# A change to a kernel

A Trainium2 kernel in raw Bass. Each change is traced through the code before it is run; then its result is given, and at the end why.

## The inputs

From the reference program:

~~~python
kernel_name = 'mk_decoder_postln_d1_seqx_r8_1a0ea6'
~~~

The reference program's inputs, by name, type and shape:

~~~text
x: float32 [32, 128, 128]
ctx_1024: float32 [32, 128, 128]
L0_attn_Wq: float32 [128, 128]
L0_attn_Wk: float32 [128, 128]
L0_attn_Wv: float32 [128, 128]
L0_xattn_igate_w: float32 [8, 384]
L0_xattn_igate_b: float32 [8]
L0_xattn_fgate_w: float32 [8, 384]
L0_xattn_fgate_b: float32 [8]
L0_xattn_out_w: float32 [128]
L0_ffn_W_A: float32 [8, 64, 128]
L0_ffn_W_B: float32 [8, 256, 64]
L0_ffn_W_up: float32 [8, 256, 128]
L0_ffn_W_down: float32 [8, 128, 256]
~~~

## The kernel

This version passes the check below. Parts that the changes do not touch are left out, as marked.

~~~python
from contextlib import ExitStack
import concourse.bass as bass
from concourse import mybir
ALU = mybir.AluOpType
ACT = mybir.ActivationFunctionType
F32 = mybir.dt.float32
F32R = mybir.dt.float32r
BF16 = mybir.dt.bfloat16
AX_X = mybir.AxisListType.X
NORM_EPS = 1e-5
GATE_EPS = 1e-6
MASKED = 1e30
class Stage:
    def __init__(self, sem, per):
        self.sem, self.per = sem, per
    def at(self, g, k=None):
        k = self.per if k is None else k
        return g.j * (2 * self.per) + (g.off * self.per + k)
    def at_parity(self, g):
        return g.j * self.per + (g.off // 2 + 1) * self.per
class Group:
    def __init__(self, j, off):
        self.j, self.off = j, off
    def back(self, n):
        return Group(self.j, self.off - n)
    def number(self):
        return self.j * 2 + self.off
    def first(self, n):
        return isinstance(self.j, int) and self.number() < n
def decoder_kernel(nc, x, ctx_in, wq, wk, wv, igate_w, igate_b, fgate_w, fgate_b, out_w,
                   w_a, w_b, w_up, w_down, out):
    B, S, D = x.shape
    H = igate_b.shape[0]
    DH = D // H
    E, R, _ = w_a.shape
    F = w_up.shape[1]
    FB = F // 128
    G = 4
    N = G * S
    GROUPS = B // G
    HG = 4
    HALVES = G * H // HG
    AC = E * R // 128
    VW = 2 * DH + 1
    GH = G * H
# ... lines 46 to 49 left out
    with ExitStack() as ctx:
        def sb(name, shape, dt=F32):
            return ctx.enter_context(nc.sbuf_tensor(name, shape, dt))
        def psum(name, shape, dt=F32):
            return ctx.enter_context(nc.psum_tensor(name, shape, dt))
        def sem(name):
            return ctx.enter_context(nc.semaphore(name))
        def stage(name, per=1):
            return Stage(sem(name), per)
        psG = [psum(f"psG{i}", [128, N]) for i in range(2)]
        psU = [psum(f"psU{i}", [128, N]) for i in range(2)]
# ... lines 61 to 63 left out
        psC = psum("psC", [128, 512])
        ident = sb("ident", [128, 128])
        identb = sb("identb", [128, 128], BF16)
        future = sb("future", [128, HG, 128], BF16)
        headmask = sb("headmask", [128, H])
        restart = sb("restart", [128, G, E])
        epsilon = sb("epsilon", [128, G])
        minushalf = sb("minushalf", [128, GH])
        plushalf = sb("plushalf", [128, GH])
        ones = sb("ones", [GH, 128])
        y_out = sb("y_out", [S, G, D])
        wq_n, wk_n, wv_n = (y_out[:, i, :] for i in range(3))
        gate_n = sb("gate_n", [2 * H, 3 * D])
        gbias = sb("gbias", [2 * GH, 1])
# ... lines 78 to 155 left out
        acc = [sb(f"acc{i}", [S, G, D]) for i in range(2)]
        x2hi = [sb(f"x2hi{i}", [D, G, S], F32R) for i in range(2)]
        x2lo = [sb(f"x2lo{i}", [D, G, S], F32R) for i in range(2)]
        hidsq = [sb(f"hidsq{i}", [S, E * R]) for i in range(2)]
        sc2 = sb("sc2", [S, G, E])
        score = sb("score", [S, G, E])
        top8 = sb("top8", [S, G, 8])
        is1 = sb("is1", [S, G])
        lim = sb("lim", [S, G])
        above = sb("above", [S, G, E])
        equal = sb("equal", [S, G, E])
        rank = sb("rank", [S, G, E])
        inlim = sb("inlim", [S, G, E])
        chosen2 = sb("chosen2", [S, G, E])
        chosen = sb("chosen", [S, G, E])
        sdiff = sb("sdiff", [S, G, E])
        sexp = sb("sexp", [S, G, E])
        wexp = sb("wexp", [S, G, E])
        wden = sb("wden", [S, G])
        winv = sb("winv", [S, G])
        wtok = [sb(f"wtok{i}", [S, G, E]) for i in range(2)]
        tanh = [sb(f"tanh{i}", [128, N]) for i in range(2)]
        silu2 = [sb(f"silu2{i}", [128, N]) for i in range(2)]
        hid = [[sb(f"hid{i}{f}", [128, N]) for f in range(FB)] for i in range(2)]
        bn6c = sb("bn6c", [S, G, 6])
        mv3 = sb("mv3", [S, G, 2])
        var3 = sb("var3", [S, G])
        rstd3 = sb("rstd3", [S, G])
        w_loaded = sem("w_loaded")
        e_loaded = sem("e_loaded")
        const_step = sem("const_step")
        const_ready = sem("const_ready")
        prep_ps = sem("prep_ps")
        prep_out = sem("prep_out")
        prep_hi = sem("prep_hi")
# ... lines 191 to 220 left out
        res2_out, bn2_out, mv2_out = stage("res2_out", G), stage("bn2_out", G), stage("mv2_out", G)
        var2_out, rstd2_out, x2_out = stage("var2_out"), stage("rstd2_out"), stage("x2_out")
        x2T_ps, x2hi_out, x2lo_out = stage("x2T_ps"), stage("x2hi_out"), stage("x2lo_out")
        hid_ps, hidsq_out = stage("hid_ps", G), stage("hidsq_out", G)
        sc2_out, score_out = stage("sc2_out", G), stage("score_out")
        top_out, is1_out, lim_out = stage("top_out"), stage("is1_out"), stage("lim_out")
        eq_out, rank_out, inlim_out = stage("eq_out"), stage("rank_out"), stage("inlim_out")
        ch2_out, sel_out, sdiff_out = stage("ch2_out"), stage("sel_out"), stage("sdiff_out")
        sexp_out, wexp_out, wden_out = stage("sexp_out"), stage("wexp_out"), stage("wden_out")
        winv_out, wtok_out = stage("winv_out"), stage("wtok_out")
        g_ps, u2_ps = stage("g_ps", E * FB), stage("u2_ps", E * FB)
        tanh_out, silu_out, hid_out = stage("tanh_out", E * FB), stage("silu_out", E * FB), stage("hid_out", E * FB)
        y_ps, acc_out = stage("y_ps", E), stage("acc_out", E)
        bn3_out, mv3_out, var3_out = stage("bn3_out"), stage("mv3_out"), stage("var3_out")
        rstd3_out, y_ready = stage("rstd3_out"), stage("y_ready")
        stored = stage("stored", 16)
        UP_BANKS = B_BANKS = E * FB // 4
        GW_BANKS = E // 2
        NAMES = ["small"] + [("wbT", i) for i in range(B_BANKS)] + [("gw", i) for i in range(GW_BANKS)]
        NAMES += [("up", i) for i in range(UP_BANKS)] + ["wa"] + [("down", i) for i in range(UP_BANKS)]
        PREP = list(enumerate(NAMES))
        SPLITS = [i for i in NAMES if i == "wa" or i[0] in ("gw", "up")]
        prep_banks = [psG[0], psG[1], psU[0], psU[1]]
        def prep_bank(n):
            return prep_banks[n % 4]
        def expert_steps():
            for e in range(E):
                yield "gu", e, 0
                if e:
                    yield "down", e - 1
                yield "gu", e, 1
                if e == 0:
                    yield "router",
            yield "down", E - 1
            yield "stats",
        AB = [("xT", 1), ("zv", 1), ("logits", 2), ("pT", 2), ("att", 1), ("x1", 2), ("x1T", 1),
              ("gates", 1), ("scan", 2), ("am", 1)]
        for k in range(HALVES + 1):
            AB += [(("half", k), 0)]
            if k and k % 2 == 0:
                AB += [(("norm", k // 2 - 1), 0 if k < HALVES else 2)]
            if k >= 3 and k % 2 == 1:
                AB += [(("head", k // 2 - 1), 0)]
        AB += [(("head", G - 1), 1), ("x2", 2), ("x2T", 1)]
        AB += [(("hidden", b), b % 2) for b in range(G)]
        AB += [("scores", 2)]
        def both_stages():
            experts = list(expert_steps())
            def take(n):
                while experts and (n > 0 or experts[0][0] == "router"):
                    n -= experts[0][0] in ("gu", "down")
                    yield "C", experts.pop(0)
            yield "C", ("finish",)
            for step, n in AB:
                yield "AB", step
                yield from take(n)
            while experts:
                yield "C", experts.pop(0)
        def whole_program(eng, prep, ab, c):
            def both(g):
                for part, step in both_stages():
                    if part == "AB":
                        ab(Group(g.j, g.off + 1), step)
                    elif step[0] != "finish":
                        c(g, step)
                    elif not g.first(1):
                        c(g.back(1), step)
            todo = list(PREP)
            for n, (step, _) in enumerate(AB):
                for item in todo[:2]:
                    prep(item)
                del todo[:2]
                ab(Group(0, 0), step)
            for item in todo:
                prep(item)
            both(Group(0, 0))
            with eng.Fori(0, (GROUPS - 2) // 2) as j:
                both(Group(j, 1))
                both(Group(j, 2))
            c(Group(0, GROUPS - 2), ("finish",))
            for step in expert_steps():
                c(Group(0, GROUPS - 1), step)
            c(Group(0, GROUPS - 1), ("finish",))
        def plain_wait(eng):
            eng.wait_ge(const_ready, 1)
        def spread_heads(eng, half):
            heads = slice(half * HG, (half + 1) * HG)
            return eng.tensor_tensor(amaxd[:, heads, :],
                                     amax2[:].bitcast(F32).unsqueeze(1).to_broadcast([2 * GH, HG, S]),
                                     head_rows[:, heads].unsqueeze(2).to_broadcast([2 * GH, HG, S]), ALU.mult)
        block = ctx.enter_context(nc.Block())
        @block.sync
        def _(sp):
            def load(g):
                p = g.off % 2
                if not g.first(2):
                    sp.wait_ge(res1_out.sem, res1_out.at(g.back(2)))
                    sp.wait_ge(cT_ps.sem, cT_ps.at(g.back(2)))
                    sp.wait_ge(vc_out.sem, vc_out.at(g.back(2)))
                i = g.number()
                src_x = x_g[i] if isinstance(i, int) else x_g[bass.ds(i, 1)].rearrange("g n b e -> (g n) b e")
                src_c = c_g[i] if isinstance(i, int) else c_g[bass.ds(i, 1)].rearrange("g n b e -> (g n) b e")
                sp.dma_start(xin[p][:], src_x).then_inc(x_loaded[p].sem, 16)
                sp.dma_start(cin[p][:], src_c).then_inc(c_loaded[p].sem, 16)
            def store(g):
                p = g.off % 2
                i = g.number()
                dst = o_g[i] if isinstance(i, int) else o_g[bass.ds(i, 1)].rearrange("g n b e -> (g n) b e")
                sp.wait_ge(y_ready.sem, y_ready.at(g))
                sp.dma_start(dst, y_out[:]).then_inc(stored.sem, 16)
            load(Group(0, 0))
            for t, src in ((wq_n, wq), (wk_n, wk), (wv_n, wv)):
                sp.dma_start(t, src).then_inc(w_loaded, 16)
            sp.dma_start(gate_n[0:H, :], igate_w).then_inc(w_loaded, 16)
            sp.dma_start(gate_n[H:2 * H, :], fgate_w).then_inc(w_loaded, 16)
            for b in range(G):
                sp.dma_start(gbias[b * H:(b + 1) * H, :], igate_b.rearrange("(h a) -> h a", a=1)).then_inc(w_loaded, 16)
                sp.dma_start(gbias[GH + b * H:GH + (b + 1) * H, :],
                             fgate_b.rearrange("(h a) -> h a", a=1)).then_inc(w_loaded, 16)
            sp.dma_start(outw[:], out_w.rearrange("(a d) -> a d", a=1).to_broadcast([128, D])).then_inc(w_loaded, 16)
            sp.dma_start(wb_n[:], w_b.rearrange("e (k f) r -> f e k r", f=128)).then_inc(e_loaded, 16)
            sp.dma_start(wup_n[:], w_up.rearrange("e (k f) h -> f e k h", f=128)).then_inc(e_loaded, 16)
            sp.dma_start(wa_r[:], w_a.rearrange("e r h -> r e h")).then_inc(e_loaded, 16)
            sp.dma_start(wa_n[:], w_a.rearrange("(c a) r h -> (a r) c h", a=2)).then_inc(e_loaded, 16)
            sp.dma_start(wdn_n[:], w_down.rearrange("e h (k f) -> h e k f", f=128)).then_inc(e_loaded, 16)
            load(Group(0, 1))
            load(Group(0, 2))
            store(Group(0, 0))
            with sp.Fori(0, (GROUPS - 4) // 2) as j:
                load(Group(j, 3))
                store(Group(j, 1))
                load(Group(j, 4))
                store(Group(j, 2))
            load(Group(0, GROUPS - 1))
            for i in range(GROUPS - 3, GROUPS):
                store(Group(0, i))
            sp.wait_ge(stored.sem, stored.at(Group(0, GROUPS - 1)))
        W_DMAS = 3 + 2 + 2 * G + 1
        E_DMAS = 5
        @block.gpsimd
        def _(pool):
            steps = [0]
            def done(ins):
                steps[0] += 1
                ins.then_inc(const_step, 1)
                pool.wait_ge(const_step, steps[0])
            done(pool.memset(ident[:], 0.0))
            done(pool.affine_select(out=ident[:], in_=ident[:], pattern=[[-1, 128]], base=0,
                                    channel_multiplier=1, compare_op=ALU.not_equal, fill=1.0))
            done(pool.tensor_copy(identb[:], ident[:]))
            done(pool.memset(ones[:], 1.0))
            done(pool.memset(epsilon[:], NORM_EPS))
            done(pool.memset(minushalf[:], -0.5))
            done(pool.memset(plushalf[:], 0.5))
            done(pool.memset(future[:], 0.0))
            done(pool.affine_select(out=future[:], in_=future[:], pattern=[[0, HG], [1, 128]], base=0,
                                    channel_multiplier=-1, compare_op=ALU.is_ge, fill=MASKED))
            done(pool.memset(headmask[:], 1.0))
            done(pool.affine_select(out=headmask[:], in_=headmask[:], pattern=[[-DH, H]], base=0,
                                    channel_multiplier=1, compare_op=ALU.is_ge, fill=0.0))
# ... lines 381 to 397 left out
            def rstd(g, mv, var, out_, mv_stage, var_stage, out_stage, readers):
                pool.wait_ge(mv_stage.sem, mv_stage.at(g))
                if not g.first(1):
                    pool.wait_ge(readers.sem, readers.at(g.back(1)))
                pool.tensor_tensor(var[:], mv[:, :, 1], epsilon[:, 0:G], ALU.add).then_inc(var_stage.sem, 1)
                pool.wait_ge(var_stage.sem, var_stage.at(g))
                pool.tensor_tensor(out_[:], var[:], minushalf[:, 0:G], ALU.pow).then_inc(out_stage.sem, 1)
            def mask_heads(b):
                pool.tensor_tensor(kmask[:, b % 2, :, :], cT[:, b, :].unsqueeze(1).to_broadcast([D, H, S]),
                                   headmask[:].unsqueeze(2).to_broadcast([D, H, S]),
                                   ALU.mult).then_inc(kmask_out.sem, 1)
            def ab(g, step):
                p = g.off % 2
                if step == "pT":
# ... lines 412 to 414 left out
                    pool.tensor_tensor(vaug[:, :, 0:DH], cin[p][:].rearrange("t b (h d) -> t (b h) d", d=DH),
                                       vmean[:].unsqueeze(2).to_broadcast([S, GH, DH]),
                                       ALU.subtract).then_inc(vc_out.sem, 1)
                    pool.wait_ge(vc_out.sem, vc_out.at(g))
                    for b in range(G):
# ... lines 420 to 448 left out
                elif step == "scores":
                    pool.wait_ge(sc2_out.sem, sc2_out.at(g))
                    if not g.first(1):
                        pool.wait_ge(sdiff_out.sem, sdiff_out.at(g.back(1)))
                    pool.tensor_tensor(score[:].rearrange("p g e -> p (g e)"), sc2[:].rearrange("p g e -> p (g e)"),
                                       plushalf[:], ALU.pow).then_inc(score_out.sem, 1)
            def c(g, step):
                if step[0] == "stats":
                    rstd(g, mv3, var3, rstd3, mv3_out, var3_out, rstd3_out, y_ready)
            whole_program(pool, lambda item: None, ab, c)
        @block.tensor
        def _(pe):
            pe.wait_ge(const_ready, 1)
            pe.wait_ge(w_loaded, 16 * W_DMAS)
            def prep(numbered):
                n, item = numbered
# ... lines 465 to 494 left out
            def split_product(out_, w_hi, w_lo, x_hi, x_lo):
                pe.matmul(out_, w_lo, x_hi, start=True, stop=False)
                pe.matmul(out_, w_hi, x_lo, start=False, stop=False)
                return pe.matmul(out_, w_hi, x_hi, start=False, stop=True)
# ... lines 499 to 616 left out
            def c(g, step):
                p = g.off % 2
                xh, xl = (t[p][:].rearrange("e b s -> e (b s)") for t in (x2hi, x2lo))
                if step[0] == "gu":
                    e, f = step[1], step[2]
                    n = e * FB + f
                    if n == 0:
                        pe.wait_ge(x2lo_out.sem, x2lo_out.at(g))
                        pe.wait_ge(x2hi_out.sem, x2hi_out.at(g))
                    cols = slice(f * 128, (f + 1) * 128)
                    if e:
                        pe.wait_ge(silu_out.sem, silu_out.at(g, n - 1))
                    elif not g.first(1):
                        pe.wait_ge(silu_out.sem, silu_out.at(g.back(1)))
                    split_product(psG[f][:], gw_hi[:, e, cols], gw_lo[:, e, cols], xh, xl).then_inc(g_ps.sem, 1)
                    if e:
                        pe.wait_ge(hid_out.sem, hid_out.at(g, n - 1))
                    elif not g.first(1):
                        pe.wait_ge(hid_out.sem, hid_out.at(g.back(1)))
                    split_product(psU[f][:], uw_hi[:, e, cols], uw_lo[:, e, cols], xh, xl).then_inc(u2_ps.sem, 1)
                elif step[0] == "down":
                    e = step[1]
                    pe.wait_ge(hid_out.sem, hid_out.at(g, e * FB + FB))
                    if e:
                        pe.wait_ge(acc_out.sem, acc_out.at(g, e))
                    elif not g.first(1):
                        pe.wait_ge(acc_out.sem, acc_out.at(g.back(1)))
                    for b in range(G):
                        for f in range(FB):
                            ins = pe.matmul(psY[:, b, :], hid[e % 2][f][:, b * S:(b + 1) * S], dwT[:, e, f, :],
                                            start=(f == 0), stop=(f == FB - 1))
                    ins.then_inc(y_ps.sem, 1)
            whole_program(pe, prep, ab, c)
        @block.scalar
        def _(act):
# ... lines 652 to 665 left out
            def ab(g, step):
# ... lines 667 to 699 left out
                elif step == "gates":
# ... lines 701 to 703 left out
                    if not g.first(1):
                        act.wait_ge(logf_out.sem, logf_out.at(g.back(1)))
                    act.activation(f_ln[:], f_exp[:], ACT.Ln, bias=1.0).then_inc(fln_out.sem, 1)
                elif step == "am":
                    act.wait_ge(am_ps.sem, am_ps.at(g))
                    if not g.first(1):
                        act.wait_ge(nrm_out.sem, nrm_out.at(g.back(1)))
                    act.activation(expm[:], psA[:, GH:2 * GH], ACT.Exp, scale=-1.0).then_inc(expm_out.sem, 1)
                elif step[0] == "half":
                    k = step[1]
# ... lines 714 to 722 left out
                elif step == "x2T":
                    act.wait_ge(x2T_ps.sem, x2T_ps.at(g))
                    if not g.first(2):
                        act.wait_ge(u2_ps.sem, u2_ps.at(g.back(2)))
                    act.copy(x2hi[p][:].rearrange("e b s -> e (b s)"), psA[:]).then_inc(x2hi_out.sem, 1)
                elif step[0] == "hidden":
                    b = step[1]
                    act.wait_ge(hid_ps.sem, hid_ps.at(g, b + 1))
                    if b >= 2:
                        act.wait_ge(sc2_out.sem, sc2_out.at(g, b - 1))
                    elif not g.first(1):
                        act.wait_ge(sc2_out.sem, sc2_out.at(g.back(1)))
                    act.activation(hidsq[b % 2][:], [psB, psC][b % 2][:], ACT.Square).then_inc(hidsq_out.sem, 1)
            def c(g, step):
                if step[0] == "gu":
                    e, f = step[1], step[2]
                    n = e * FB + f
                    act.wait_ge(g_ps.sem, g_ps.at(g, n + 1))
                    if e:
                        act.wait_ge(silu_out.sem, silu_out.at(g, n - 1))
                    elif not g.first(1):
                        act.wait_ge(silu_out.sem, silu_out.at(g.back(1)))
                    act.activation(tanh[f][:], psG[f][:], ACT.Tanh, scale=0.5).then_inc(tanh_out.sem, 1)
                elif step[0] == "router":
                    act.wait_ge(sdiff_out.sem, sdiff_out.at(g))
                    if not g.first(1):
                        act.wait_ge(wexp_out.sem, wexp_out.at(g.back(1)))
                    act.activation(sexp[:], sdiff[:], ACT.Exp).then_inc(sexp_out.sem, 1)
            whole_program(act, lambda item: None, ab, c)
        @block.vector
        def _(dve):
            def prep(numbered):
                n, item = numbered
                ps = prep_bank(n)
                dve.wait_ge(prep_ps, n + 1)
# ... lines 758 to 791 left out
                dve.wait_ge(prep_hi, SPLITS.index(item) + 1)
                dve.tensor_tensor(lo, ps[:], hi.bitcast(F32), ALU.subtract).then_inc(prep_out, 1)
            def layer_stats(g, src, bn, mv, bn_stage, mv_stage):
                for b in range(G):
                    ins = dve.bn_stats(bn[:, b, :], src[:, b, :])
                ins.then_inc(bn_stage.sem, 1)
                plain_wait(dve)
                dve.wait_ge(bn_stage.sem, bn_stage.at(g))
                for b in range(G):
                    ins = dve.bn_aggr(mv[:, b, :], bn[:, b, :])
                ins.then_inc(mv_stage.sem, 1)
            def normalize(g, dst, src, mv, rstd, rstd_stage, out_stage):
                dve.wait_ge(rstd_stage.sem, rstd_stage.at(g))
                for b in range(G):
                    ins = dve.tensor_scalar(dst[:, b, :], src[:, b, :], mv[:, b, 0:1], rstd[:, b:b + 1],
                                            ALU.subtract, ALU.mult)
                ins.then_inc(out_stage.sem, 1)
            def ab(g, step):
                p = g.off % 2
                if step == "xT":
# ... lines 812 to 817 left out
                    if not g.first(1):
                        dve.wait_ge(vc_out.sem, vc_out.at(g.back(1)))
                    dve.tensor_scalar(vmean[:], vsum[:], 1.0 / DH, None, ALU.mult).then_inc(vmean_out.sem, 1)
                elif step == "zv":
                    dve.wait_ge(v_ps.sem, v_ps.at(g))
# ... lines 823 to 825 left out
                elif step == "logits":
# ... lines 827 to 830 left out
                    if not g.first(1):
                        dve.wait_ge(probs_out.sem, probs_out.at(g.back(1)))
                    dve.tensor_scalar(negmax[:], rowmax[:], -1.0, None, ALU.mult).then_inc(negmax_out.sem, 1)
                elif step == "pT":
                    dve.wait_ge(probs_out.sem, probs_out.at(g))
                    dve.tensor_scalar(rowsum_n[:], rowsum[:], float(D) ** 0.5, None, ALU.mult).then_inc(rown_out.sem, 1)
                    dve.wait_ge(rown_out.sem, rown_out.at(g))
                    dve.reciprocal(rowinv[:], rowsum_n[:]).then_inc(rowinv_out.sem, 1)
# ... lines 839 to 864 left out
                elif step == "scan":
                    dve.wait_ge(fln_out.sem, fln_out.at(g))
                    dve.scalar_tensor_tensor(out=logf[:], in0=f_in[:], scalar=0.0, in1=f_ln[:], op0=ALU.min,
                                             op1=ALU.subtract).then_inc(logf_out.sem, 1)
                    dve.wait_ge(logf_out.sem, logf_out.at(g))
                    dve.tensor_tensor_scan(cumf[:], ones[:], logf[:], 0.0, ALU.mult, ALU.add)\
# ... lines 871 to 874 left out
                    dve.scalar_tensor_tensor(out=arow[:], in0=psC[0:GH, 0:S], scalar=gbias[0:GH, 0:1], in1=cumf[:],
                                             op0=ALU.add, op1=ALU.subtract).then_inc(arow_out.sem, 1)
                    dve.wait_ge(arow_out.sem, arow_out.at(g))
                    if not g.first(1):
# ... lines 879 to 884 left out
                    dve.tensor_copy(amax2[0:GH, :], amax[:]).then_inc(amaxhi_out.sem, 1)
                    dve.tensor_tensor(mrow[:], cumf[:], amax[:], ALU.add).then_inc(mrow_out.sem, 1)
                    dve.wait_ge(amaxhi_out.sem, amaxhi_out.at(g))
                    dve.tensor_tensor(amax2[GH:2 * GH, :], amax[:], amax2[0:GH, :].bitcast(F32), ALU.subtract)\
# ... lines 889 to 899 left out
                elif step[0] == "half":
                    k = step[1]
                    if k < HALVES:
# ... lines 903 to 908 left out
                        dve.scalar_tensor_tensor(out=cmat[k % 2][:].rearrange("t h s -> t (h s)"), in0=psC[:],
                                                 scalar=float(DH) ** -0.5,
                                                 in1=decay[k % 2][:].rearrange("t h s -> t (h s)"),
                                                 op0=ALU.mult, op1=ALU.mult).then_inc(cmat_out.sem, 1)
                elif step[0] == "norm":
                    b = step[1]
# ... lines 915 to 925 left out
                    dve.wait_ge(usq_out.sem, usq_out.at(g, b + 1))
                    dve.tensor_reduce(uss[:, heads], usq[:], AX_X, ALU.add).then_inc(uss_out.sem, 1)
                    dve.wait_ge(nrm_out.sem, nrm_out.at(g, b + 1))
                    dve.tensor_scalar(nrm_e[:, heads], nrm[:, heads], GATE_EPS, NORM_EPS ** 0.5, ALU.add, ALU.mult)\
# ... lines 930 to 940 left out
                elif step[0] == "head":
# ... lines 942 to 951 left out
                    dve.bn_stats(bn6b[:, b, :], res2[:, b, :]).then_inc(bn2_out.sem, 1)
                    plain_wait(dve)
                    if b == 0 and not g.first(1):
                        dve.wait_ge(var2_out.sem, var2_out.at(g.back(1)))
                    dve.wait_ge(bn2_out.sem, bn2_out.at(g, b + 1))
                    dve.bn_aggr(mv2[:, b, :], bn6b[:, b, :]).then_inc(mv2_out.sem, 1)
                elif step == "x2":
                    if not g.first(2):
                        dve.wait_ge(y_ready.sem, y_ready.at(g.back(2)))
                    normalize(g, acc[p], res2, mv2, rstd2, rstd2_out, x2_out)
                elif step == "x2T":
                    dve.wait_ge(x2hi_out.sem, x2hi_out.at(g))
                    if not g.first(2):
                        dve.wait_ge(u2_ps.sem, u2_ps.at(g.back(2)))
                    dve.tensor_tensor(x2lo[p][:].rearrange("e b s -> e (b s)"), psA[:],
                                      x2hi[p][:].rearrange("e b s -> e (b s)").bitcast(F32),
                                      ALU.subtract).then_inc(x2lo_out.sem, 1)
                elif step[0] == "hidden":
                    b = step[1]
                    dve.wait_ge(hidsq_out.sem, hidsq_out.at(g, b + 1))
                    if b == 0 and not g.first(1):
                        dve.wait_ge(score_out.sem, score_out.at(g.back(1)))
                    dve.tensor_reduce(sc2[:, b, :], hidsq[b % 2][:].rearrange("n (e r) -> n e r", r=R), AX_X, ALU.add)\
                        .then_inc(sc2_out.sem, 1)
            def c(g, step):
                p = g.off % 2
                if step[0] == "gu":
                    e, f = step[1], step[2]
                    n = e * FB + f
                    dve.wait_ge(tanh_out.sem, tanh_out.at(g, n + 1))
                    dve.scalar_tensor_tensor(out=silu2[f][:], in0=tanh[f][:], scalar=1.0, in1=psG[f][:],
                                             op0=ALU.add, op1=ALU.mult).then_inc(silu_out.sem, 1)
                    dve.wait_ge(silu_out.sem, silu_out.at(g, n + 1))
                    dve.wait_ge(u2_ps.sem, u2_ps.at(g, n + 1))
                    if e >= 2:
                        dve.wait_ge(y_ps.sem, y_ps.at(g, e - 1))
                    elif not g.first(1):
                        dve.wait_ge(y_ps.sem, y_ps.at(g.back(1)))
                    dve.scalar_tensor_tensor(out=hid[e % 2][f][:], in0=silu2[f][:], scalar=0.5, in1=psU[f][:],
                                             op0=ALU.mult, op1=ALU.mult).then_inc(hid_out.sem, 1)
                elif step[0] == "down":
                    e = step[1]
                    dve.wait_ge(y_ps.sem, y_ps.at(g, e + 1))
                    if e == 0:
                        dve.wait_ge(wtok_out.sem, wtok_out.at(g))
# ... lines 997 to 999 left out
                        dve.wait_ge(acc_out.sem, acc_out.at(g, e))
                    for b in range(G):
                        ins = dve.scalar_tensor_tensor(out=acc[p][:, b, :], in0=psY[:, b, :],
                                                       scalar=wtok[p][:, b, e:e + 1], in1=acc[p][:, b, :],
                                                       op0=ALU.mult, op1=ALU.add)
                    ins.then_inc(acc_out.sem, 1)
                elif step[0] == "router":
                    def token(t):
                        return t.unsqueeze(2).to_broadcast([S, G, E])
                    plain_wait(dve)
                    dve.wait_ge(score_out.sem, score_out.at(g))
                    for b in range(G):
                        ins = dve.max(top8[:, b, :], score[:, b, :])
                    ins.then_inc(top_out.sem, 1)
                    dve.wait_ge(top_out.sem, top_out.at(g))
                    dve.tensor_tensor(is1[:], top8[:, :, 0], top8[:, :, 1], ALU.is_gt).then_inc(is1_out.sem, 1)
                    dve.tensor_tensor(above[:], score[:], token(top8[:, :, 1]), ALU.is_gt)
                    dve.tensor_tensor(equal[:], score[:], token(top8[:, :, 1]), ALU.is_equal).then_inc(eq_out.sem, 1)
                    if not g.first(1):
                        dve.wait_ge(sexp_out.sem, sexp_out.at(g.back(1)))
                    dve.tensor_tensor(sdiff[:], score[:], token(top8[:, :, 0]), ALU.subtract).then_inc(sdiff_out.sem, 1)
                    dve.wait_ge(is1_out.sem, is1_out.at(g))
                    dve.tensor_scalar(lim[:], is1[:], -1.0, 2.0, ALU.mult, ALU.add).then_inc(lim_out.sem, 1)
                    dve.wait_ge(eq_out.sem, eq_out.at(g))
                    dve.tensor_tensor_scan(rank[:].rearrange("p g e -> p (g e)"), restart[:].rearrange("p g e -> p (g e)"),
                                           equal[:].rearrange("p g e -> p (g e)"), 0.0, ALU.mult, ALU.add)\
                        .then_inc(rank_out.sem, 1)
                    dve.wait_ge(rank_out.sem, rank_out.at(g))
                    dve.wait_ge(lim_out.sem, lim_out.at(g))
                    dve.tensor_tensor(inlim[:], rank[:], token(lim[:]), ALU.is_le).then_inc(inlim_out.sem, 1)
                    dve.wait_ge(inlim_out.sem, inlim_out.at(g))
                    dve.tensor_tensor(chosen2[:], inlim[:], equal[:], ALU.mult).then_inc(ch2_out.sem, 1)
                    dve.wait_ge(ch2_out.sem, ch2_out.at(g))
                    dve.tensor_tensor(chosen[:], chosen2[:], above[:], ALU.add).then_inc(sel_out.sem, 1)
                    dve.wait_ge(sel_out.sem, sel_out.at(g))
                    dve.wait_ge(sexp_out.sem, sexp_out.at(g))
                    dve.tensor_tensor(wexp[:], chosen[:], sexp[:], ALU.mult).then_inc(wexp_out.sem, 1)
                    dve.wait_ge(wexp_out.sem, wexp_out.at(g))
                    dve.tensor_reduce(wden[:], wexp[:], AX_X, ALU.add).then_inc(wden_out.sem, 1)
                    dve.wait_ge(wden_out.sem, wden_out.at(g))
                    dve.reciprocal(winv[:], wden[:]).then_inc(winv_out.sem, 1)
                    dve.wait_ge(winv_out.sem, winv_out.at(g))
                    dve.tensor_tensor(wtok[p][:], wexp[:], token(winv[:]), ALU.mult).then_inc(wtok_out.sem, 1)
                elif step[0] == "stats":
                    dve.wait_ge(acc_out.sem, acc_out.at(g))
                    if not g.first(1):
                        dve.wait_ge(var3_out.sem, var3_out.at(g.back(1)))
                    layer_stats(g, acc[p], bn6c, mv3, bn3_out, mv3_out)
                elif step[0] == "finish":
                    if not g.first(1):
                        dve.wait_ge(stored.sem, stored.at(g.back(1)))
                    normalize(g, y_out, acc[p], mv3, rstd3, rstd3_out, y_ready)
            whole_program(dve, prep, ab, c)
_INS = ["x", "ctx_1024", "L0_attn_Wq", "L0_attn_Wk", "L0_attn_Wv", "L0_xattn_igate_w", "L0_xattn_igate_b",
        "L0_xattn_fgate_w", "L0_xattn_fgate_b", "L0_xattn_out_w", "L0_ffn_W_A", "L0_ffn_W_B", "L0_ffn_W_up",
        "L0_ffn_W_down"]
def kernel(**inputs):
    import numpy as np
# ... lines 1058 to 1061 left out
    for name in _INS:
        a = np.ascontiguousarray(inputs[name])
        arrays[f"in_{name}"] = a
        args.append(nc.dram_tensor(f"in_{name}", a.shape, mybir.dt.from_np(a.dtype), kind="ExternalInput").ap())
    args.append(nc.dram_tensor("out_0", inputs["x"].shape, F32, kind="ExternalOutput").ap())
# ... lines 1067 to 1070 left out
~~~

## The check

Each version is built for the chip and then run in the instruction-level simulator with its race detector on. The run must end, and the outputs must be finite and agree with the reference within bounds. A version can fail by a data race, a semaphore race, a deadlock, NaN or inf, wrong values, a read of memory that it has not written, or a refusal by the build. The simulator fills memory that was never written with NaN and refuses most reads of bytes that still belong to an earlier tile.

## Change 1, to the kernel above

~~~diff
--- before.py
+++ after.py
@@ -67,6 +67,7 @@
         future = sb("future", [128, HG, 128], BF16)
         headmask = sb("headmask", [128, H])
         restart = sb("restart", [128, G, E])
+        minusone = sb("minusone", [128, G])
         epsilon = sb("epsilon", [128, G])
         minushalf = sb("minushalf", [128, GH])
         plushalf = sb("plushalf", [128, GH])
@@ -161,6 +162,7 @@
         score = sb("score", [S, G, E])
         top8 = sb("top8", [S, G, 8])
         is1 = sb("is1", [S, G])
+        smax = sb("smax", [S, G])
         lim = sb("lim", [S, G])
         above = sb("above", [S, G, E])
         equal = sb("equal", [S, G, E])
@@ -177,10 +179,14 @@
         tanh = [sb(f"tanh{i}", [128, N]) for i in range(2)]
         silu2 = [sb(f"silu2{i}", [128, N]) for i in range(2)]
         hid = [[sb(f"hid{i}{f}", [128, N]) for f in range(FB)] for i in range(2)]
+        up = sb("up", [128, N])
+        POOL_BLOCKS = (1,)
         bn6c = sb("bn6c", [S, G, 6])
         mv3 = sb("mv3", [S, G, 2])
         var3 = sb("var3", [S, G])
         rstd3 = sb("rstd3", [S, G])
+        negmean3 = sb("negmean3", [S, G])
+        nmr3 = sb("nmr3", [S, G])
         w_loaded = sem("w_loaded")
         e_loaded = sem("e_loaded")
         const_step = sem("const_step")
@@ -224,12 +230,16 @@
         hid_ps, hidsq_out = stage("hid_ps", G), stage("hidsq_out", G)
         sc2_out, score_out = stage("sc2_out", G), stage("score_out")
         top_out, is1_out, lim_out = stage("top_out"), stage("is1_out"), stage("lim_out")
+        above_out, smax_out, nmr3_out = stage("above_out"), stage("smax_out"), stage("nmr3_out")
+        negmean3_out = stage("negmean3_out")
+        up_out = stage("up_out", E)
+        hid_pool_out = stage("hid_pool_out", E)
         eq_out, rank_out, inlim_out = stage("eq_out"), stage("rank_out"), stage("inlim_out")
         ch2_out, sel_out, sdiff_out = stage("ch2_out"), stage("sel_out"), stage("sdiff_out")
         sexp_out, wexp_out, wden_out = stage("sexp_out"), stage("wexp_out"), stage("wden_out")
         winv_out, wtok_out = stage("winv_out"), stage("wtok_out")
         g_ps, u2_ps = stage("g_ps", E * FB), stage("u2_ps", E * FB)
-        tanh_out, silu_out, hid_out = stage("tanh_out", E * FB), stage("silu_out", E * FB), stage("hid_out", E * FB)
+        tanh_out, silu_out, hid_out = stage("tanh_out", E * FB), stage("silu_out", E * FB), stage("hid_out", E)
         y_ps, acc_out = stage("y_ps", E), stage("acc_out", E)
         bn3_out, mv3_out, var3_out = stage("bn3_out"), stage("mv3_out"), stage("var3_out")
         rstd3_out, y_ready = stage("rstd3_out"), stage("y_ready")
@@ -245,12 +255,12 @@
             return prep_banks[n % 4]
         def expert_steps():
             for e in range(E):
-                yield "gu", e, 0
+                for f in range(FB):
+                    yield "gu", e, f
                 if e:
                     yield "down", e - 1
-                yield "gu", e, 1
-                if e == 0:
-                    yield "router",
+                else:
+                    yield "weights",
             yield "down", E - 1
             yield "stats",
         AB = [("xT", 1), ("zv", 1), ("logits", 2), ("pT", 2), ("att", 1), ("x1", 2), ("x1T", 1),
@@ -263,11 +273,11 @@
                 AB += [(("head", k // 2 - 1), 0)]
         AB += [(("head", G - 1), 1), ("x2", 2), ("x2T", 1)]
         AB += [(("hidden", b), b % 2) for b in range(G)]
-        AB += [("scores", 2)]
+        AB += [("scores", 0), ("choose", 2)]
         def both_stages():
             experts = list(expert_steps())
             def take(n):
-                while experts and (n > 0 or experts[0][0] == "router"):
+                while experts and (n > 0 or experts[0][0] == "weights"):
                     n -= experts[0][0] in ("gu", "down")
                     yield "C", experts.pop(0)
             yield "C", ("finish",)
@@ -369,6 +379,7 @@
                                     channel_multiplier=1, compare_op=ALU.not_equal, fill=1.0))
             done(pool.tensor_copy(identb[:], ident[:]))
             done(pool.memset(ones[:], 1.0))
+            done(pool.memset(minusone[:], -1.0))
             done(pool.memset(epsilon[:], NORM_EPS))
             done(pool.memset(minushalf[:], -0.5))
             done(pool.memset(plushalf[:], 0.5))
@@ -454,7 +465,22 @@
                                        plushalf[:], ALU.pow).then_inc(score_out.sem, 1)
             def c(g, step):
                 if step[0] == "stats":
+                    pool.wait_ge(mv3_out.sem, mv3_out.at(g))
+                    pool.tensor_tensor(negmean3[:], mv3[:, :, 0], minusone[:, 0:G], ALU.mult).then_inc(negmean3_out.sem, 1)
                     rstd(g, mv3, var3, rstd3, mv3_out, var3_out, rstd3_out, y_ready)
+                    pool.wait_ge(rstd3_out.sem, rstd3_out.at(g))
+                    pool.wait_ge(negmean3_out.sem, negmean3_out.at(g))
+                    pool.tensor_tensor(nmr3[:], negmean3[:], rstd3[:], ALU.mult).then_inc(nmr3_out.sem, 1)
+                elif step[0] == "gu" and step[2] in POOL_BLOCKS:
+                    e, f = step[1], step[2]
+                    n = e * FB + f
+                    pool.wait_ge(silu_out.sem, silu_out.at(g, n + 1))
+                    pool.wait_ge(up_out.sem, up_out.at(g, e + 1))
+                    if e >= 2:
+                        pool.wait_ge(y_ps.sem, y_ps.at(g, e - 1))
+                    elif not g.first(1):
+                        pool.wait_ge(y_ps.sem, y_ps.at(g.back(1)))
+                    pool.tensor_tensor(hid[e % 2][f][:], silu2[f][:], up[:], ALU.mult).then_inc(hid_pool_out.sem, 1)
             whole_program(pool, lambda item: None, ab, c)
         @block.tensor
         def _(pe):
@@ -629,14 +655,16 @@
                     elif not g.first(1):
                         pe.wait_ge(silu_out.sem, silu_out.at(g.back(1)))
                     split_product(psG[f][:], gw_hi[:, e, cols], gw_lo[:, e, cols], xh, xl).then_inc(g_ps.sem, 1)
+                    psU_out = up_out if f in POOL_BLOCKS else hid_out
                     if e:
-                        pe.wait_ge(hid_out.sem, hid_out.at(g, n - 1))
+                        pe.wait_ge(psU_out.sem, psU_out.at(g, e))
                     elif not g.first(1):
-                        pe.wait_ge(hid_out.sem, hid_out.at(g.back(1)))
+                        pe.wait_ge(psU_out.sem, psU_out.at(g.back(1)))
                     split_product(psU[f][:], uw_hi[:, e, cols], uw_lo[:, e, cols], xh, xl).then_inc(u2_ps.sem, 1)
                 elif step[0] == "down":
                     e = step[1]
-                    pe.wait_ge(hid_out.sem, hid_out.at(g, e * FB + FB))
+                    pe.wait_ge(hid_out.sem, hid_out.at(g, e + 1))
+                    pe.wait_ge(hid_pool_out.sem, hid_pool_out.at(g, e + 1))
                     if e:
                         pe.wait_ge(acc_out.sem, acc_out.at(g, e))
                     elif not g.first(1):
@@ -734,6 +762,7 @@
                         act.wait_ge(sc2_out.sem, sc2_out.at(g.back(1)))
                     act.activation(hidsq[b % 2][:], [psB, psC][b % 2][:], ACT.Square).then_inc(hidsq_out.sem, 1)
             def c(g, step):
+                p = g.off % 2
                 if step[0] == "gu":
                     e, f = step[1], step[2]
                     n = e * FB + f
@@ -743,11 +772,26 @@
                     elif not g.first(1):
                         act.wait_ge(silu_out.sem, silu_out.at(g.back(1)))
                     act.activation(tanh[f][:], psG[f][:], ACT.Tanh, scale=0.5).then_inc(tanh_out.sem, 1)
-                elif step[0] == "router":
+                    if f in POOL_BLOCKS:
+                        act.wait_ge(u2_ps.sem, u2_ps.at(g, n + 1))
+                        if e:
+                            act.wait_ge(hid_pool_out.sem, hid_pool_out.at(g, e))
+                        elif not g.first(1):
+                            act.wait_ge(hid_pool_out.sem, hid_pool_out.at(g.back(1)))
+                        act.activation(up[:], psU[f][:], ACT.Copy, scale=0.5).then_inc(up_out.sem, 1)
+                elif step[0] == "weights":
                     act.wait_ge(sdiff_out.sem, sdiff_out.at(g))
                     if not g.first(1):
                         act.wait_ge(wexp_out.sem, wexp_out.at(g.back(1)))
                     act.activation(sexp[:], sdiff[:], ACT.Exp).then_inc(sexp_out.sem, 1)
+                elif step[0] == "finish":
+                    act.wait_ge(nmr3_out.sem, nmr3_out.at(g))
+                    if not g.first(1):
+                        act.wait_ge(stored.sem, stored.at(g.back(1)))
+                    for b in range(G):
+                        ins = act.activation(y_out[:, b, :], acc[p][:, b, :], ACT.Identity,
+                                             bias=nmr3[:, b:b + 1], scale=rstd3[:, b:b + 1])
+                    ins.then_inc(y_ready.sem, 1)
             whole_program(act, lambda item: None, ab, c)
         @block.vector
         def _(dve):
@@ -800,6 +844,8 @@
                 for b in range(G):
                     ins = dve.bn_aggr(mv[:, b, :], bn[:, b, :])
                 ins.then_inc(mv_stage.sem, 1)
+            def token(t):
+                return t.unsqueeze(2).to_broadcast([S, G, E])
             def normalize(g, dst, src, mv, rstd, rstd_stage, out_stage):
                 dve.wait_ge(rstd_stage.sem, rstd_stage.at(g))
                 for b in range(G):
@@ -973,14 +1019,45 @@
                         dve.wait_ge(score_out.sem, score_out.at(g.back(1)))
                     dve.tensor_reduce(sc2[:, b, :], hidsq[b % 2][:].rearrange("n (e r) -> n e r", r=R), AX_X, ALU.add)\
                         .then_inc(sc2_out.sem, 1)
+                elif step == "choose":
+                    plain_wait(dve)
+                    dve.wait_ge(sc2_out.sem, sc2_out.at(g))
+                    for b in range(G):
+                        ins = dve.max(top8[:, b, :], sc2[:, b, :])
+                    ins.then_inc(top_out.sem, 1)
+                    dve.wait_ge(top_out.sem, top_out.at(g))
+                    dve.tensor_tensor(equal[:], sc2[:], token(top8[:, :, 1]), ALU.is_equal).then_inc(eq_out.sem, 1)
+                    dve.tensor_tensor(is1[:], top8[:, :, 0], top8[:, :, 1], ALU.is_gt).then_inc(is1_out.sem, 1)
+                    dve.tensor_tensor(above[:], sc2[:], token(top8[:, :, 1]), ALU.is_gt).then_inc(above_out.sem, 1)
+                    dve.wait_ge(eq_out.sem, eq_out.at(g))
+                    dve.tensor_tensor_scan(rank[:].rearrange("p g e -> p (g e)"), restart[:].rearrange("p g e -> p (g e)"),
+                                           equal[:].rearrange("p g e -> p (g e)"), 0.0, ALU.mult, ALU.add)\
+                        .then_inc(rank_out.sem, 1)
+                    dve.wait_ge(is1_out.sem, is1_out.at(g))
+                    dve.tensor_scalar(lim[:], is1[:], -1.0, 2.0, ALU.mult, ALU.add).then_inc(lim_out.sem, 1)
+                    dve.wait_ge(rank_out.sem, rank_out.at(g))
+                    dve.wait_ge(lim_out.sem, lim_out.at(g))
+                    dve.tensor_tensor(inlim[:], rank[:], token(lim[:]), ALU.is_le).then_inc(inlim_out.sem, 1)
+                    dve.wait_ge(inlim_out.sem, inlim_out.at(g))
+                    dve.tensor_tensor(chosen2[:], inlim[:], equal[:], ALU.mult).then_inc(ch2_out.sem, 1)
+                    dve.wait_ge(ch2_out.sem, ch2_out.at(g))
+                    dve.wait_ge(above_out.sem, above_out.at(g))
+                    dve.tensor_tensor(chosen[:], chosen2[:], above[:], ALU.add).then_inc(sel_out.sem, 1)
             def c(g, step):
                 p = g.off % 2
                 if step[0] == "gu":
                     e, f = step[1], step[2]
                     n = e * FB + f
                     dve.wait_ge(tanh_out.sem, tanh_out.at(g, n + 1))
+                    silu2_used = hid_pool_out if f in POOL_BLOCKS else hid_out
+                    if e:
+                        dve.wait_ge(silu2_used.sem, silu2_used.at(g, e))
+                    elif not g.first(1):
+                        dve.wait_ge(silu2_used.sem, silu2_used.at(g.back(1)))
                     dve.scalar_tensor_tensor(out=silu2[f][:], in0=tanh[f][:], scalar=1.0, in1=psG[f][:],
                                              op0=ALU.add, op1=ALU.mult).then_inc(silu_out.sem, 1)
+                    if f in POOL_BLOCKS:
+                        return
                     dve.wait_ge(silu_out.sem, silu_out.at(g, n + 1))
                     dve.wait_ge(u2_ps.sem, u2_ps.at(g, n + 1))
                     if e >= 2:
@@ -1003,34 +1080,13 @@
                                                        scalar=wtok[p][:, b, e:e + 1], in1=acc[p][:, b, :],
                                                        op0=ALU.mult, op1=ALU.add)
                     ins.then_inc(acc_out.sem, 1)
-                elif step[0] == "router":
-                    def token(t):
-                        return t.unsqueeze(2).to_broadcast([S, G, E])
-                    plain_wait(dve)
+                elif step[0] == "weights":
                     dve.wait_ge(score_out.sem, score_out.at(g))
-                    for b in range(G):
-                        ins = dve.max(top8[:, b, :], score[:, b, :])
-                    ins.then_inc(top_out.sem, 1)
-                    dve.wait_ge(top_out.sem, top_out.at(g))
-                    dve.tensor_tensor(is1[:], top8[:, :, 0], top8[:, :, 1], ALU.is_gt).then_inc(is1_out.sem, 1)
-                    dve.tensor_tensor(above[:], score[:], token(top8[:, :, 1]), ALU.is_gt)
-                    dve.tensor_tensor(equal[:], score[:], token(top8[:, :, 1]), ALU.is_equal).then_inc(eq_out.sem, 1)
+                    dve.tensor_reduce(smax[:], score[:], AX_X, ALU.max).then_inc(smax_out.sem, 1)
+                    dve.wait_ge(smax_out.sem, smax_out.at(g))
                     if not g.first(1):
                         dve.wait_ge(sexp_out.sem, sexp_out.at(g.back(1)))
-                    dve.tensor_tensor(sdiff[:], score[:], token(top8[:, :, 0]), ALU.subtract).then_inc(sdiff_out.sem, 1)
-                    dve.wait_ge(is1_out.sem, is1_out.at(g))
-                    dve.tensor_scalar(lim[:], is1[:], -1.0, 2.0, ALU.mult, ALU.add).then_inc(lim_out.sem, 1)
-                    dve.wait_ge(eq_out.sem, eq_out.at(g))
-                    dve.tensor_tensor_scan(rank[:].rearrange("p g e -> p (g e)"), restart[:].rearrange("p g e -> p (g e)"),
-                                           equal[:].rearrange("p g e -> p (g e)"), 0.0, ALU.mult, ALU.add)\
-                        .then_inc(rank_out.sem, 1)
-                    dve.wait_ge(rank_out.sem, rank_out.at(g))
-                    dve.wait_ge(lim_out.sem, lim_out.at(g))
-                    dve.tensor_tensor(inlim[:], rank[:], token(lim[:]), ALU.is_le).then_inc(inlim_out.sem, 1)
-                    dve.wait_ge(inlim_out.sem, inlim_out.at(g))
-                    dve.tensor_tensor(chosen2[:], inlim[:], equal[:], ALU.mult).then_inc(ch2_out.sem, 1)
-                    dve.wait_ge(ch2_out.sem, ch2_out.at(g))
-                    dve.tensor_tensor(chosen[:], chosen2[:], above[:], ALU.add).then_inc(sel_out.sem, 1)
+                    dve.tensor_tensor(sdiff[:], score[:], token(smax[:]), ALU.subtract).then_inc(sdiff_out.sem, 1)
                     dve.wait_ge(sel_out.sem, sel_out.at(g))
                     dve.wait_ge(sexp_out.sem, sexp_out.at(g))
                     dve.tensor_tensor(wexp[:], chosen[:], sexp[:], ALU.mult).then_inc(wexp_out.sem, 1)
@@ -1045,10 +1101,6 @@
                     if not g.first(1):
                         dve.wait_ge(var3_out.sem, var3_out.at(g.back(1)))
                     layer_stats(g, acc[p], bn6c, mv3, bn3_out, mv3_out)
-                elif step[0] == "finish":
-                    if not g.first(1):
-                        dve.wait_ge(stored.sem, stored.at(g.back(1)))
-                    normalize(g, y_out, acc[p], mv3, rstd3, rstd3_out, y_ready)
             whole_program(dve, prep, ab, c)
 _INS = ["x", "ctx_1024", "L0_attn_Wq", "L0_attn_Wk", "L0_attn_Wv", "L0_xattn_igate_w", "L0_xattn_igate_b",
         "L0_xattn_fgate_w", "L0_xattn_fgate_b", "L0_xattn_out_w", "L0_ffn_W_A", "L0_ffn_W_B", "L0_ffn_W_up",
~~~

### Trace

1. The hunks, in order.
- New SBUF tensors `minusone`, `smax`, `up` [128, N], `negmean3`, `nmr3`; `POOL_BLOCKS = (1,)`.
- New stages `above_out`, `smax_out`, `nmr3_out`, `negmean3_out`, `up_out` (E), `hid_pool_out` (E); `hid_out` goes from E*FB to E per group.
- `expert_steps`: gu e,0; gu e,1; down e-1; "router" becomes "weights". AB gains "choose".
- Pool: memset of `minusone`; "stats" writes `negmean3`, `nmr3`; "gu" f=1 writes `hid[e%2][1]`.
- PE: waits before `psU[f]` and "down" recounted.
- ScalarE: copies `psU[1]` to `up`; takes over "finish" (`y_out`, `y_ready`).
- VectorE: "choose" works on `sc2`; a new wait before `silu2`; "weights" uses `smax`; "finish" removed.

2. Counts. The old generator yields f=0 and f=1 only, with `g_ps` at E*FB, so FB=2. `score` [S,G,E] is paired with `plushalf` [128,GH], so E=H. Per group `hid_out` now gets E increments (VectorE, f=0), `up_out` E, `hid_pool_out` E, `silu_out` 2E. Each semaphore has one incrementing engine; `y_ready` moves wholly to ScalarE. If lines 381 to 397 count with `steps[0]`, the extra `done` is absorbed; those lines are left out, as are prep and kernel.

3. `psU[0]`. PE waits `hid_out.at(g, e)`: for e=1 count 1, the VectorE read at e=0; for e=E-1 count E-1; for e=0 the whole previous group. `psU[1]`: PE waits `up_out.at(g, e)`, the ScalarE copy of e-1. ScalarE reads it after `u2_ps.at(g, n + 1)`, n=2e+1, that is count 2e+2, the matmul of (e,1). Only ScalarE reads `psU[1]` now, so no two engines meet on the bank.

4. `psG[f]`. The wait `silu_out.at(g, n - 1)` counts through step n-2, the same f of expert e-1. For (1,1): n=3, count 2, silu of (0,1). Correct under the new order.

5. `up`. Does ScalarE overwrite it under the Pool read? `act.wait_ge(hid_pool_out.sem, hid_pool_out.at(g, e))` covers e-1, and the `back(1)` branch covers e=0. Pool reads after `up_out.at(g, e + 1)`. `silu2[1]`: VectorE waits `hid_pool_out.at(g, e)` before rewriting; Pool reads after `silu_out.at(g, n + 1)`. `hid[e%2][1]`: Pool waits `y_ps.at(g, e - 1)`, which for e=2 is count 1, down 0. PE "down" waits both `hid_out` and `hid_pool_out` at e+1. All Pool operands are SBUF. The value silu2 × (0.5·psU) matches the old product.

6. Cycles. Order per group: gu00, gu01, weights, gu10, gu11, down0, gu20. VectorE silu(1,1) needs `hid_pool_out` 1, which needs silu(0,1) and up(0), both earlier steps. PE gu(2,0) follows down0 in every stream; `y_ps.at(g, 1)` points back. ScalarE "finish" of g-1 stands first in `both` and needs `nmr3_out` from the previous "stats". "weights" of g needs `score_out` and `sel_out` of g, produced in the previous `both`. Every wait points to an earlier step of the common order or to work issued before it in the same step, so no cycle forms.

7. "finish" on ScalarE. `nmr3_out.at(g)` follows the Pool wait on `rstd3_out.at(g)`, so `rstd3` is written. `acc[p]` is final through the chain `acc_out`, `mv3_out`, `nmr3_out`. `stored.at(g.back(1))` guards `y_out`. For g=0 the early readers of `wq_n` in `y_out` lie far upstream of that chain. VectorE "x2" waits `y_ready.at(g.back(2))` before rewriting `acc[p]`. The value acc·rstd − mean·rstd is the normalisation. Scale and bias are fp32 [P,1] pointers, which the Trainium skill's ScalarE: Activation LUTs page allows.

8. Pool "stats" rewrites. `nmr3` and `rstd3` of g+1 follow `readers.at(g.back(1))` on `y_ready` inside `rstd`. `negmean3` of g+1 versus the `nmr3` read of g, both on Pool: between them `rstd` has not yet waited on `y_ready`, since the `negmean3` line comes first. But `mv3_out.at(g+1)` needs VectorE silu steps of g+1, which wait `tanh_out`, issued by ScalarE after its wait on `nmr3_out.at(g)`. For the tail, `c(GROUPS-2, finish)` precedes the last experts too. Ordered by that chain.

9. `mv3` read by the new Pool line. VectorE `bn_aggr` of g+1 is guarded by `var3_out.at(g.back(1))`. The `negmean3` instruction is issued before the `var3` one; the GPSIMD Engine Reference states that each core starts N+1 after finishing its share of N and that completion needs all eight cores, so `var3_out` implies the read is done. The chain of step 8 orders it as well, because `nmr3` waited `negmean3_out`.

10. `sc2` has new VectorE readers in "choose" of g (max, `equal`, `above`). The next writer is VectorE "hidden" of g+1. The reads carry `top_out`, `eq_out`, `above_out`, and VectorE waits on all three within "choose". The first read follows `dve.wait_ge(sc2_out.sem, sc2_out.at(g))`. The Pool read at "scores" is concurrent but read against read.

11. `chosen`, single-buffered. "choose" of g+1 ends `both(g)`; "weights" of g is taken early in `both(g)`: xT takes gu00, zv takes gu01 and then weights. The read by `wexp` of g is followed by `dve.wait_ge(wexp_out.sem, wexp_out.at(g))`, before the rewrite. `sel_out.at(g)` covers the write. `rank`, `lim`, `inlim`, `chosen2`, `is1`, `top8`: each reader's increment is waited on later in the same step or in "weights". `top8` readers `is1`, `equal`, `above` are all waited. Closed by those waits.

12. `score`, `smax`, `sdiff`. `smax` is written after `score_out.at(g)` and read after `smax_out.at(g)`. Pool rewrites `score` after `sdiff_out.at(g.back(1))`; the `sdiff` instruction followed the `smax_out` wait, so both readers are done. The rewrite of `smax` for g+1 follows VectorE's wait on `sexp_out.at(g)`, which is downstream of `sdiff_out`. The removed `plain_wait` reappears in "choose".

13. Values. Choosing on `sc2` instead of `score = sc2 ** 0.5`: the square root is monotone on sums of squares, so the top two agree, apart from near ties that rounding could merge. `smax` equals the old `top8[:, :, 0]`. `dve.max` reads E floats as before.

14. `x2hi[p]`, `x2lo[p]` rewrites wait `u2_ps.at(g.back(2))`, whose count is unchanged. Lines 997 to 999 of VectorE "down" are left out. Growth in SBUF is one [128, N] fp32 tensor, 2 KiB per partition at N=512, plus small ones, and six semaphores; neither total can be formed from the printed lines.

15. Weighing. No unordered access, cycle or miscount appears in the printed lines. The riskiest new access is the Pool write of `negmean3` over the previous `nmr3` read, closed through `act.wait_ge(nmr3_out.sem, nmr3_out.at(g))` and the `tanh_out` chain. Next comes `up`, closed by the `hid_pool_out.at(g, e)` wait. Remaining risk lies in space and semaphore limits, which cannot be summed here. The version is expected to pass.

Verdict before the run: it passes the check (chance of passing: 73 in 100).

### Result

The version passed the check.

## Why change 1 passed

A near version failed with a data race:

~~~text
RaceCondition: Single-core race (core 0)
WRITE(silu20) without proper synchronization with prior op READ(silu20) which is DVE instruction #1406, but this WRITE is only synchronized with DVE instructions through #1405.
Prior Instruction I-5067 : DVE TensorScalarPtr wait:S[y_ps]>=56 out=[dt.float32@hid10_set:[[512, 128], [1, 512]]] in=[dt.float32@silu20_set:[[512, 128], [1, 512]], 0.5, dt.float32@psU0_set:[[512, 128], [1, 512]]] op0=AluOpType.mult reverse0=False op1=AluOpType.mult reverse1=False apply_transpose=False is_tensor_scalar_addr=False is_scalar_tensor_tensor=True is_tensor_tensor_scan=False negate_second_output=False  update:S[hid_out]++1
[cut]
~~~

From that version to this one:

~~~diff
--- before.py
+++ after.py
@@ -1050,8 +1050,9 @@
                     n = e * FB + f
                     dve.wait_ge(tanh_out.sem, tanh_out.at(g, n + 1))
-                    if f in POOL_BLOCKS and e:
-                        dve.wait_ge(hid_pool_out.sem, hid_pool_out.at(g, e))
-                    elif f in POOL_BLOCKS and not g.first(1):
-                        dve.wait_ge(hid_pool_out.sem, hid_pool_out.at(g.back(1)))
+                    silu2_used = hid_pool_out if f in POOL_BLOCKS else hid_out
+                    if e:
+                        dve.wait_ge(silu2_used.sem, silu2_used.at(g, e))
+                    elif not g.first(1):
+                        dve.wait_ge(silu2_used.sem, silu2_used.at(g.back(1)))
                     dve.scalar_tensor_tensor(out=silu2[f][:], in0=tanh[f][:], scalar=1.0, in1=psG[f][:],
                                              op0=ALU.add, op1=ALU.mult).then_inc(silu_out.sem, 1)
~~~

The weak place is `silu2[0]`. VectorE reads it in the `hid[e % 2][f]` product and rewrites it at the next expert. In the kernel before the change, step (e,1) ran `dve.wait_ge(silu_out.sem, silu_out.at(g, n + 1))` on an instruction issued after that read, which covered the rewrite. The change adds `if f in POOL_BLOCKS: return` ahead of that wait. The `tanh_out` chain reaches back only to `silu_out.at(g, n - 1)`, the instruction just before the read.

`silu2_used = hid_pool_out if f in POOL_BLOCKS else hid_out` closes the gap. For f=0 it waits on `hid_out.at(g, e)`, the increment of the read at e-1.

The near version waited only when `f in POOL_BLOCKS`. Its message names WRITE(silu20) against READ(silu20) by I-5067 (#1406, output `hid10`, updating `hid_out`), with the write synchronized only through #1405, likely the preceding silu write. The pair likely lies in the last group, where no AB step with VectorE waits falls between experts.

The rule comes from the message: for the race detector, issue order on VectorE does not order a write after a read; a wait or an explicit drain must. The Trainium skill's page VectorE: DVE Perf Modes reports a stale same-engine read after a write, not this direction. Harm on a chip is not run.

The trace in hindsight. The forecast was right. Its reasons missed the deciding place. Step 5 traced `silu2[1]` only, no step examined `silu2[0]` or the `silu_out` wait skipped by the new `return`, and step 15 ranked `negmean3` riskiest. Steps 3 to 6 recounted the other new waits correctly.

Step 3 is false in "Only ScalarE reads `psU[1]` now": `prep_banks` holds `psU[1]`, and VectorE's `prep` reads `prep_bank(n)`. The claim holds for the expert steps alone. Step 11 is false in saying that "choose" of g+1 ends `both(g)`: it is the last AB step, and `("choose", 2)` is followed by two expert steps and "stats". The ordering of `chosen` argued there still holds.

Steps 2 and 14 rested on left-out lines. The pass settles the SBUF, semaphore-count and `steps[0]` doubts for the build and simulator, and step 13's near-tie doubt for these inputs.

To carry over. When a change moves part of a raw Bass step to another engine and returns early, list the waits that the return skips and recheck the buffers that stayed on the old engine: each rewrite needs a wait at or after its last reader's increment, even on the same engine, where an explicit drain serves too. Test this on the loop tail, where no interleaved steps supply waits by accident.
